# A change to a kernel

A Trainium2 kernel in raw Bass. Each change is traced through the code before it is run; then its result is given, and at the end why.

## The kernel

This version passes the check below. Parts that the changes do not touch are left out, as marked.

~~~python
from contextlib import ExitStack
import concourse.bass as bass
from concourse import mybir
P = 128
ACT = mybir.ActivationFunctionType
ALU = mybir.AluOpType
F32 = mybir.dt.float32
F16 = mybir.dt.float16
I32 = mybir.dt.int32
AX_X = mybir.AxisListType.X
EPS = 1e-5
Z_SCALE = 256.0
W_SCALE = 64.0
G_SCALE = 64.0
QKV_SCALE = Z_SCALE * W_SCALE
# ... lines 16 to 20 left out
    def __init__(self, base, front, layer=None):
        self.base, self.front, self.layer = base, front, layer
        self.static = layer is None
# ... lines 24 to 26 left out
        self.index = step.base + k
        self.parity = k % 2
        self.static = step.static
        self.exists = not step.static or 0 <= k < sequences * layers
        self.layer = k // sequences if step.static else step.layer
        self.sequence = self.index - self.layer * sequences
        self.first_two = step.static and k < 2
# ... lines 34 to 36 left out
def two_layers(nc, x, cond_t, mask0_row, mask1_row, mask0_col, mask1_col, identity, indicators,
               columns, rows, w_in, w_emb, w_out, out):
    B, S, D = x.shape
    L = w_in.shape[0]
    TE = w_emb.shape[1]
    T, C, EC = S // P, D // P, TE // P
    DH = (32, 16)
    HEADS = [D // d for d in DH]
    HC = [P // d for d in DH]
    N = T * D
    LAST = B * L
# ... lines 48 to 52 left out
    with ctx:
        def sb(name, shape, dt=F32):
            return ctx.enter_context(nc.sbuf_tensor(name, shape, dt))
        def pair(name, shape, dt=F32):
            return [sb(f"{name}{i}", shape, dt) for i in range(2)]
        def bank(name):
            return ctx.enter_context(nc.psum_tensor(name, [P, 512], F32))
        def sem(name):
            return ctx.enter_context(nc.semaphore(name))
        x_all = sb("x_all", [P, B * N])
# ... lines 63 to 66 left out
        w_raw = [sb(f"w_raw{l}", [P, C * 3 * D]) for l in range(L)]
        wo_raw = [sb(f"wo_raw{l}", [P, C * D]) for l in range(L)]
        bo = 2 * D
        wemb = [sb(f"wemb{l}", [P, EC * 2 * D]) for l in range(L)]
        row_b = [sb(f"row_b{l}", [P, 3 * D]) for l in range(L)]
        w_hi = [sb(f"w_hi{l}", [P, C * 3 * D], F16) for l in range(L)]
        w_lo = [sb(f"w_lo{l}", [P, C * 3 * D], F16) for l in range(L)]
        w_tmp = sb("w_tmp", [P, C * 3 * D])
# ... lines 75 to 84 stand in the diff
        cond_s = sb("cond_s", [P, EC * B])
        cond_t2 = sb("cond_t2", [P, EC * B])
        film = sb("film", [P, 4 * B])
        item_col = [sb(f"item_col{l}", [P, B * 6]) for l in range(L)]
        m0c = sb("m0c", [P, B * T])
        m1c = sb("m1c", [P, B * T], I32)
        m0r = sb("m0r", [B, S])
        m1r = sb("m1r", [B, S], I32)
# ... lines 93 to 106 stand in the diff
        y_rsum, y_n = pair("y_rsum", [P, T * 16]), pair("y_n", [P, N])
        y_stats, y_mv, y_rstd = pair("y_stats", [P, T * 6]), pair("y_mv", [P, T * 2]), pair("y_rstd", [P, T])
        y_nm, y_shift, y_z = pair("y_nm", [P, T]), pair("y_shift", [P, T]), pair("y_z", [P, N])
        icol = pair("icol", [P, 2 * C])
        h, th, g = pair("h", [P, N]), pair("th", [P, N]), pair("g", [P, N])
        g_hi, g_lo = pair("g_hi", [P, N], F16), pair("g_lo", [P, N], F16)
        ps_zk = bank("ps_zk")
        ps_qv = [bank(f"ps_qv{t}") for t in range(T)]
        ps_eo = bank("ps_eo")
        ps_qy = bank("ps_qy")
        ps_att = bank("ps_att")
        ps_y = [bank(f"ps_y{t}") for t in range(T)]
        const_in, cond_in, col_in, mask_in = map(sem, ("const_in", "cond_in", "col_in", "mask_in"))
        w_in_s = [sem(f"w_in{l}") for l in range(L)]
        w_late_in = [sem(f"w_late_in{l}") for l in range(L)]
        x_in = [sem(f"x_in{i}") for i in range(2)]
        m_row_in = [sem(f"m_row_in{i}") for i in range(2)]
        mask_rows_made, mask_rows_out = sem("mask_rows_made"), sem("mask_rows_out")
        ln_b_ready, w_scaled, w_hi_made, w_ready = map(sem, ("ln_b_ready", "w_scaled", "w_hi_made", "w_ready"))
        wo_scaled, wo_hi_made, wo_ready = map(sem, ("wo_scaled", "wo_hi_made", "wo_ready"))
        rows_done, rows_made, rows_scaled, rows_split = map(sem, ("rows_done", "rows_made", "rows_scaled", "rows_split"))
        rows_ready, ck_done, ck_made, ck_ready = map(sem, ("rows_ready", "ck_done", "ck_made", "ck_ready"))
        film_done, film_made, film_mixed, item_col_ready = map(
            sem, ("film_done", "film_made", "film_mixed", "item_col_ready"))
# ... lines 131 to 138 stand in the diff
        q_max_ready, q_sub_ready, v_ready, eq_ready = map(sem, ("q_max_ready", "q_sub_ready", "v_ready", "eq_ready"))
        turned_done, ek_row_ready, eq_t_ready = map(sem, ("turned_done", "ek_row_ready", "eq_t_ready"))
        k_rsum_ready, att_done, att_s_ready, att_t_done, att_t_ready = map(
# ... lines 142 to 149 stand in the diff
        block = ctx.enter_context(nc.Block())
        def wait_apart(engine, item, *waits):
            if not item.static:
                for _, value in waits:
                    engine.compute_val(value)
                engine.wait_ge(waits[0][0], 1)
            for semaphore, value in waits:
                engine.wait_ge(semaphore, value)
        def steps(engine, run):
            for front in range(0, 6):
                run(Step(0, front))
            with engine.Fori(6, B - 1, 2) as r:
                for u in range(2):
                    run(Step(r, u, 0))
            for front in range(B, B + 6):
                run(Step(0, front))
# ... lines 166 to 172 stand in the diff
        def part(tile, i, width=D):
            return tile[:, i * width:(i + 1) * width]
        @block.sync
        def _(sp):
# ... lines 177 to 180 left out
            sp.dma_start(m1r[:, :], mask1_row).then_inc(mask_in, 16)
            sp.dma_start(row_b[0][:, :], rows[0].partition_broadcast(P)).then_inc(w_in_s[0], 16)
            sp.wait_ge(mask_rows_made, L)
            for l in range(L):
# ... lines 185 to 191 stand in the diff
                        sp.wait_ge(k_add_ready, j - 1)
                    row = mask_dram[m.layer, m.sequence] if m.static else mask_dram[m.layer, bass.ds(m.sequence, 1), :].rearrange("a n -> (a n)")
                    sp.dma_start(m_row[p][:, :], row.partition_broadcast(P)).then_inc(m_row_in[p], 16)
                if s.static and s.front == 2:
                    with sp.Fori(2, B - 1, 2) as b:
                        for u in range(2):
                            sp.wait_ge(x_in[u], 8 * b)
                            sp.dma_start(x_all[:, bass.ds((b + u) * N, N)].rearrange("p (a t f) -> p a t f", a=1, t=T),
                                         x_dram[:, bass.ds(b + u, 1)]).then_inc(x_in[u], 16)
                if done.exists and done.layer == 1:
                    sp.wait_ge(x_new, done.index + 1)
# ... lines 203 to 208 left out
        def _(act):
            act.dma_start(x_all[:, 0:N].rearrange("p (t f) -> p t f", t=T), x_dram[:, 0]).then_inc(x_in[0], 16)
            act.dma_start(ident[:, :], identity).then_inc(const_in, 16)
            act.dma_start(head_ind[:, :], indicators).then_inc(const_in, 16)
            act.dma_start(x_all[:, N:2 * N].rearrange("p (t f) -> p t f", t=T), x_dram[:, 1]).then_inc(x_in[1], 16)
# ... lines 214 to 216 left out
            for l in range(L):
                if l:
                    act.dma_start(w_raw[l][:, :].rearrange("p (c n) -> p c n", c=C),
                                  w_in[l].rearrange("(c p) n -> p c n", p=P)).then_inc(w_in_s[l], 16)
                    act.dma_start(row_b[l][:, :], rows[l].partition_broadcast(P)).then_inc(w_in_s[l], 16)
# ... lines 222 to 226 left out
            nc.scalar.activation(cond_t2[:, :], cond[:, :], ACT.Tanh, scale=0.5).then_inc(cond_tanh, 1)
            def z_high(a):
                j, p = a.index, a.parity
                act.wait_ge(zt_done, j + 1)
                if not a.first_two:
                    act.wait_ge(qv_done[T - 1], j - 1)
                nc.scalar.activation(z_hi[p][:, :], ps_zk[:, :], ACT.Copy, scale=Z_SCALE).then_inc(z_hi_ready, 1)
            def exps_turned(a):
                j, p = a.index, a.parity
                act.wait_ge(turned_done, j + 1)
                if not a.first_two:
                    act.wait_ge(y_done, j - 1)
                nc.scalar.activation(ek_row[p][:, :], ps_eo[:, :], ACT.Copy).then_inc(ek_row_ready, 1)
                nc.scalar.activation(eq_t[p][:, :], ps_qy[:, :], ACT.Copy).then_inc(eq_t_ready, 1)
            def exp_k(a):
                j, p = a.index, a.parity
                act.wait_ge(k_neg_ready, j + 1)
                if not a.first_two:
                    act.wait_ge(turned_done, j - 1)
                    act.wait_ge(k_rsum_ready, j - 1)
                for c in range(C):
                    last = nc.scalar.activation(part(ek[p], c), part(k_neg[p], c), ACT.Exp, scale=-1.0,
                                                bias=k_neg_max[p][:, c:c + 1], accum_out=k_sum[p][:, c:c + 1])
                last.then_inc(ek_ready, 1)
            def exp_q(a):
                j, p = a.index, a.parity
                act.wait_ge(q_sub_ready, T * j + T)
                if not a.first_two:
                    act.wait_ge(turned_done, j - 1)
                nc.scalar.activation(eq[p][:, :], q_sub[p][:, :], ACT.Exp, scale=1.0 / QKV_SCALE).then_inc(eq_ready, 1)
            def condition(a):
                j, p = a.index, a.parity
                act.wait_ge(yzt_done, j + 1)
# ... lines 260 to 262 left out
                for c in range(C):
                    last = nc.scalar.activation(part(h[p], c), part(ps_qy, c), ACT.Identity,
                                                scale=icol[p][:, 2 * c:2 * c + 1], bias=icol[p][:, 2 * c + 1:2 * c + 2])
                last.then_inc(h_ready, 1)
                act.wait_ge(h_ready, j + 1)
                nc.scalar.activation(th[p][:, :], h[p][:, :], ACT.Tanh, scale=0.5).then_inc(th_ready, 1)
            def g_high(a):
                j, p = a.index, a.parity
                act.wait_ge(g_ready, j + 1)
                if not a.first_two:
                    act.wait_ge(o_done, j - 1)
                nc.scalar.activation(g_hi[p][:, :], g[p][:, :], ACT.Copy, scale=G_SCALE).then_inc(g_hi_ready, 1)
            def att_turned(a):
                j, p = a.index, a.parity
                act.wait_ge(att_t_done, j - B + 1)
# ... lines 278 to 294 stand in the diff
                    exp_q(pr)
            steps(act, step)
        @block.gpsimd
        def _(pool):
            pool.wait_ge(neg_half_made, 1)
            def indicators_in_place():
                pool.wait_ge(const_in, 32)
                first = 0
                for l in range(L):
                    for p in range(2):
                        for c in range(C):
                            base = c * (P + HC[l]) + P
# ... lines 307 to 318 stand in the diff
                    pool.wait_ge(ck_ready, a.layer + 1)
                free = [] if a.first_two else [(k_neg_ready, j - 1)]
                wait_apart(pool, a, (m_row_in[p], 8 * (j - p) + 16), *free)
                for c in range(C):
                    last = pool.tensor_scalar(part(k_add[p], c), m_row[p][:, :], ck[a.layer][:, c:c + 1], 1.0,
                                              ALU.add, ALU.mult)
                last.then_inc(k_add_ready, 1)
            def v_columns(a):
# ... lines 327 to 329 left out
                if not a.first_two:
                    pool.wait_ge(v_ready, T * (j - 1))
                first = a.sequence * 6 + 2 * C
                pool.tensor_copy(vcol[p][:, :], item_col[a.layer][:, bass.ds(first, T)]).then_inc(vcol_ready, 1)
            def ab_columns(a):
                j, p = a.index, a.parity
                if a.starts_layer:
                    pool.wait_ge(item_col_ready, a.layer + 1)
                if not a.first_two:
                    pool.wait_ge(h_ready, j - 1)
                pool.tensor_copy(icol[p][:, :], item_col[a.layer][:, bass.ds(a.sequence * 6, 2 * C)])\
# ... lines 341 to 359 stand in the diff
                    k_addend(m)
# ... lines 361 to 369 stand in the diff
            vec = nc.vector
            def constants():
                vec.memset(neg_half[:, :], -0.5).then_inc(neg_half_made, 1)
                vec.memset(sel_q[:, :], 0.0)
                vec.memset(sel_o[:, :], 0.0).then_inc(sel_cleared, 1)
                dve.wait_ge(sel_cleared, 1)
                for r in (0, 32):
                    vec.memset(sel_q[r:r + 1, :], Z_SCALE)
# ... lines 378 to 407 left out
            def layer_weights(l):
# ... lines 409 to 411 left out
                W = 3 * D
# ... lines 413 to 419 left out
                vec.tensor_tensor(w_lo[l][:, :], w_tmp[:, :], w_hi[l][:, :], ALU.subtract).then_inc(w_ready, 1)
            def out_weights(l):
                dve.wait_ge(w_late_in[l], 32)
                dve.wait_ge(w_ready, l + 1)
                vec.tensor_scalar(w_tmp[:, 0:C * D], wo_raw[l][:, :], W_SCALE, None, ALU.mult).then_inc(wo_scaled, 1)
# ... lines 425 to 427 left out
                vec.tensor_tensor(wo_lo[l][:, :], w_tmp[:, 0:C * D], wo_hi[l][:, :], ALU.subtract).then_inc(wo_ready, 1)
            def k_bias(l, bank):
                dve.wait_ge(ck_done, l + 1)
                vec.tensor_tensor(ck[l][:, :], bank[:, 0:C], col[:, 18 * l + 4:18 * l + 6], ALU.add).then_inc(ck_made, 1)
                dve.wait_ge(ck_made, l + 1)
                vec.tensor_scalar(ck[l][:, :], ck[l][:, :], QKV_SCALE, None, ALU.mult).then_inc(ck_ready, 1)
            def row_biases(l, bank):
# ... lines 435 to 451 stand in the diff
                vec.scalar_tensor_tensor(cond_s[:, :], cond_t2[:, :], 1.0, cond[:, :], ALU.add, ALU.mult)\
                   .then_inc(cond_silu, 1)
            def film_columns(l, bank, first):
                base = 18 * l
                dve.wait_ge(film_done, l + 1)
                if l:
                    dve.wait_ge(item_col_ready, l)
                for e in range(2 * C):
                    last = vec.tensor_scalar(film[:, e * B:(e + 1) * B], bank[:, first + e * B:first + (e + 1) * B], 0.5,
                                             col[:, base + 6 + e:base + 7 + e], ALU.mult, ALU.add)
                last.then_inc(film_made, 1)
                dve.wait_ge(film_made, l + 1)
                it = item_col[l][:, :].rearrange("p (b k) -> p k b", k=6)
                for c in range(C):
                    l2w, l2b = col[:, base + 10 + c:base + 11 + c], col[:, base + 12 + c:base + 13 + c]
                    vec.tensor_scalar(it[:, 2 * c, :], film[:, c * B:(c + 1) * B], 1.0, l2w, ALU.add, ALU.mult)
                    last = vec.tensor_scalar(it[:, 2 * c + 1, :], film[:, c * B:(c + 1) * B], 1.0, l2b, ALU.add, ALU.mult)
                last.then_inc(film_mixed, 1)
                dve.wait_ge(film_mixed, l + 1)
                for c in range(C):
# ... lines 472 to 478 stand in the diff
                else:
                    dve.wait_ge(x_new, j - B + 1)
# ... lines 481 to 502 stand in the diff
                vec.scalar_tensor_tensor(z_lo[p][:, :], ps_zk[:, :], Z_SCALE, z_hi[p][:, :], ALU.mult, ALU.subtract)\
                   .then_inc(z_lo_ready, 1)
            def k_shift(a):
                j, p = a.index, a.parity
                free = [] if a.first_two else [(ek_ready, j - 1)]
                wait_apart(dve, a, (k_done, j + 1), (k_add_ready, j + 1), *free)
                for c in range(C):
                    last = vec.tensor_tensor_reduce(out=part(k_neg[p], c), in0=part(ps_zk, c), in1=part(k_add[p], c),
# ... lines 511 to 538 stand in the diff
                    dve.wait_ge(y_done, j - 1)
                for c in range(C):
                    base = c * (P + HC[l])
                    dst = att_e[l][p][:, base:base + P] if l == 0 else part(att_s[p], c, P)
# ... lines 543 to 563 stand in the diff
                j, p = a.index, a.parity
                dve.wait_ge(y_n_ready, j + 1)
# ... lines 566 to 578 stand in the diff
                vec.scalar_tensor_tensor(g[p][:, :], th[p][:, :], 1.0, h[p][:, :], ALU.add, ALU.mult).then_inc(g_ready, 1)
            def g_low(a):
                j, p = a.index, a.parity
                dve.wait_ge(g_hi_ready, j + 1)
                vec.scalar_tensor_tensor(g_lo[p][:, :], g[p][:, :], G_SCALE, g_hi[p][:, :], ALU.mult, ALU.subtract)\
                   .then_inc(g_lo_ready, 1)
            def residual(a):
                j = a.index
                dve.wait_ge(o_done, j + 1)
                xs = x_all[:, bass.ds(a.sequence * N, N)]
                vec.scalar_tensor_tensor(xs, ps_eo[:, :], 1.0 / OUT_SCALE, xs, ALU.mult, ALU.add).then_inc(x_new, 1)
            constants()
            ln_bias(0)
# ... lines 592 to 638 stand in the diff
            mm, turn = nc.tensor.matmul, nc.tensor.transpose
            W = 3 * D
            def row_bias_products(l, bank):
# ... lines 642 to 648 stand in the diff
                last.then_inc(rows_done, 1)
# ... lines 650 to 656 stand in the diff
                                  ln_b[l][:, c * P:c * P + 1], start=(c == 0), stop=(c == C - 1))
                last.then_inc(ck_done, 1)
            def film_products(l, bank, first):
                pe.wait_ge(w_late_in[l], 32)
# ... lines 661 to 668 left out
            def turn_z(a):
                j, p = a.index, a.parity
                pe.wait_ge(z_ready, j + 1)
                if not (a.static and a.index == 0):
                    pe.wait_ge(k_neg_ready, j)
                for c in range(C):
                    for t in range(T):
                        last = turn(ps_zk[:, c * S + t * P:c * S + (t + 1) * P],
                                    z[p][:, t * D + c * P:t * D + (c + 1) * P], ident[:, :])
                last.then_inc(zt_done, 1)
            def project_k(a):
# ... lines 680 to 683 left out
                for d in range(C):
                    n = 0
                    for c in range(C):
                        for w, zz in ((w_hi, z_hi), (w_hi, z_lo), (w_lo, z_hi)):
                            last = mm(part(ps_zk, d), w[l][:, c * W + d * P:c * W + (d + 1) * P], part(zz[p], c),
# ... lines 689 to 709 stand in the diff
                pe.wait_ge(ek_ready, j + 1)
                if not a.first_two:
                    pe.wait_ge(x_new, j - 1)
                for t in range(T):
                    for c in range(C):
                        turn(ps_eo[:, t * D + c * P:t * D + (c + 1) * P],
                             ek[p][:, c * S + t * P:c * S + (t + 1) * P], ident[:, :])
                pe.wait_ge(eq_ready, j + 1)
# ... lines 718 to 723 left out
                last.then_inc(turned_done, 1)
            def attend(a):
                j, p, l = a.index, a.parity, a.layer
                pe.wait_ge(ek_row_ready, j + 1)
# ... lines 728 to 736 stand in the diff
                        pe.wait_ge(att_t_ready, j - B)
                    else:
                        pe.wait_ge(att_s_ready, j)
                for c in range(C):
                    for t in range(T):
                        last = mm(part(ps_att, c, P), ek_row[p][:, t * D + c * P:t * D + (c + 1) * P],
                                  v[p][:, t * D + c * P:t * D + (c + 1) * P], start=(t == 0), stop=(t == T - 1))
                last.then_inc(att_done, 1)
            def turn_att(a):
                j, p = a.index, a.parity
                pe.wait_ge(att_s_ready, j + 1)
                for c in range(C):
                    last = turn(part(ps_att, C + c, P), part(att_s[p], c, P), ident[:, :])
                last.then_inc(att_t_done, 1)
            def attention_out(a):
                j, p, l = a.index, a.parity, a.layer
                E = P + HC[l]
                pe.wait_ge(eq_t_ready, j + 1)
                if l == 0:
                    pe.wait_ge(att_s_ready, j + 1)
                else:
                    pe.wait_ge(att_t_ready, j - B + 1)
                if a.static and a.index == 0:
                    pe.wait_ge(ind_made, 1)
                    pe.wait_ge(film_made, 1)
                else:
                    pe.wait_ge(y_n_ready, j)
                for t in range(T):
                    for c in range(C):
                        last = mm(part(ps_y[t], c, E), eq_t[p][:, c * S + t * P:c * S + (t + 1) * P],
                                  part(att_e[l][p], c, E), start=True, stop=True)
                last.then_inc(y_done, 1)
            def turn_y(a):
                j, p = a.index, a.parity
                pe.wait_ge(y_z_ready, j + 1)
# ... lines 772 to 777 left out
                last.then_inc(yzt_done, 1)
            def project_out(a):
                j, p, l = a.index, a.parity, a.layer
                pe.wait_ge(g_lo_ready, j + 1)
                if a.starts_layer:
                    pe.wait_ge(wo_ready, l + 1)
                if a.next_exists:
                    pe.wait_ge(ek_row_ready, j + 2)
                for t in range(T):
                    n = 0
                    for c in range(C):
                        for gg, w in ((g_hi, wo_hi), (g_hi, wo_lo), (g_lo, wo_hi)):
# ... lines 790 to 796 stand in the diff
            pe.wait_ge(const_in, 32)
            def step(s):
                tz, pr, aa, o = (at(s, back) for back in range(1, 5))
                if pr.exists:
                    project_k(pr)
                if aa.exists:
                    turn_exps(aa)
                if pr.exists:
                    project_qv(pr, 0)
                if o.exists:
# ... lines 807 to 827 stand in the diff
def kernel(**inputs):
    import numpy as np
    import concourse.bacc as bacc
    from concourse.bass_utils import run_bass_kernel_spmd as run
    f = {n: np.asarray(a) for n, a in inputs.items()}
    P, B, S = 128, f["x"].shape[0], f["x"].shape[1]
    names = [dict(lw="L0_cond_ln_w", lb="L0_cond_ln_b", q="L0_cond_Wq", bq="L0_cond_bq", k="L0_cond_Wk", bk="L0_cond_bk",
                  v="L0_cond_Wv", bv="L0_cond_bv", e="L0_cond_W_emb", be="L0_cond_b_emb", l2w="L0_cond_ln2_w",
                  l2b="L0_cond_ln2_b", o="L0_cond_W_out", bo="L0_cond_b_out"),
             dict(lw="L1_cond_norm_scale", lb="L1_cond_norm_bias", q="L1_cond_Wq", bq="L1_cond_bq", k="L1_cond_Wk",
                  bk="L1_cond_bk", v="L1_cond_Wv", bv="L1_cond_bv", e="L1_cond_film_emb_W", be="L1_cond_film_emb_b",
                  l2w="L1_cond_film_norm_scale", l2b="L1_cond_film_norm_bias", o="L1_cond_film_out_W",
                  bo="L1_cond_film_out_b")]
# ... lines 841 to 868 left out
~~~

## The check

Each version is built for the chip and then run in the instruction-level simulator with its race detector on. The run must end, and the outputs must be finite and agree with the reference within bounds. A version can fail by a data race, a semaphore race, a deadlock, NaN or inf, wrong values, a read of memory that it has not written, or a refusal by the build. The simulator fills memory that was never written with NaN and refuses most reads of bytes that still belong to an earlier tile.

## Change 1, to the kernel above

~~~diff
--- before.py
+++ after.py
@@ -75,10 +75,9 @@
         wo_hi = [sb(f"wo_hi{l}", [P, C * D], F16) for l in range(L)]
         wo_lo = [sb(f"wo_lo{l}", [P, C * D], F16) for l in range(L)]
         ln_b = [sb(f"ln_b{l}", [P, C * P]) for l in range(L)]
-        cv = [sb(f"cv{l}", [P, D]) for l in range(L)]
         ck = [sb(f"ck{l}", [P, C]) for l in range(L)]
-        bias_hi_lo = [sb(f"bias_hi_lo{l}", [64, 2 * D], F16) for l in range(L)]
-        bias_tmp = sb("bias_tmp", [64, 4 * D])
+        bias_hi_lo = [sb(f"bias_hi_lo{l}", [64, 3 * D], F16) for l in range(L)]
+        bias_row, bias_tmp = sb("bias_row", [64, 3 * D]), sb("bias_tmp", [64, 3 * D])
         sel_q = sb("sel_q", [64, P], F16)
         sel_o = sb("sel_o", [64, P], F16)
         cond = sb("cond", [P, EC * B])
@@ -93,14 +92,13 @@
         m_add = [sb(f"m_add{l}", [B, S]) for l in range(L)]
         neg_half = sb("neg_half", [P, T])
         x_stats, x_mv, x_rstd = pair("x_stats", [P, T * 6]), pair("x_mv", [P, T * 2]), pair("x_rstd", [P, T])
-        x_ve, y_ve = pair("x_ve", [P, T]), pair("y_ve", [P, T])
+        x_ve, y_ve, x_nm, x_shift = (pair(n, [P, T]) for n in ("x_ve", "y_ve", "x_nm", "x_shift"))
         z, z_hi, z_lo = pair("z", [P, N]), pair("z_hi", [P, N], F16), pair("z_lo", [P, N], F16)
         m_row, k_add = pair("m_row", [P, S]), pair("k_add", [P, C * S])
         k_neg, k_neg_max, k_sum = pair("k_neg", [P, C * S]), pair("k_neg_max", [P, C]), pair("k_sum", [P, C])
         ek, ek_row = pair("ek", [P, C * S]), pair("ek_row", [P, N])
         q_max, q_sub, eq = pair("q_max", [P, T * 16]), pair("q_sub", [P, N]), pair("eq", [P, N])
         eq_t, v = pair("eq_t", [P, C * S]), pair("v", [P, N])
-        v_sum = pair("v_sum", [P, T])
         vcol = pair("vcol", [P, T])
         k_rsum, att_s = pair("k_rsum", [P, C]), pair("att_s", [P, C * P])
         att_e = [pair(f"att_e{l}_", [P, C * (P + HC[l])]) for l in range(L)]
@@ -131,8 +129,8 @@
         cond_tanh, cond_silu, vmask_made = map(sem, ("cond_tanh", "cond_silu", "vmask_made"))
         neg_half_made, sel_cleared, sel_made, ind_made, block_mask_made = map(
             sem, ("neg_half_made", "sel_cleared", "sel_made", "ind_made", "block_mask_made"))
-        x_bn, x_stats_ready, x_ve_ready, x_rstd_ready, z_ready = map(
-            sem, ("x_bn", "x_stats_ready", "x_ve_ready", "x_rstd_ready", "z_ready"))
+        x_bn, x_stats_ready, x_powered, x_shift_ready, z_ready = map(
+            sem, ("x_bn", "x_stats_ready", "x_powered", "x_shift_ready", "z_ready"))
         zt_done, z_hi_ready, z_lo_ready = map(sem, ("zt_done", "z_hi_ready", "z_lo_ready"))
         k_done, k_add_ready, k_neg_ready, ek_ready = map(sem, ("k_done", "k_add_ready", "k_neg_ready", "ek_ready"))
         qv_done = [sem(f"qv{t}_done") for t in range(T)]
@@ -142,8 +140,8 @@
             sem, ("k_rsum_ready", "att_done", "att_s_ready", "att_t_done", "att_t_ready"))
         y_done, y_rsum_ready, y_n_ready, y_bn, y_stats_ready = map(
             sem, ("y_done", "y_rsum_ready", "y_n_ready", "y_bn", "y_stats_ready"))
-        y_ve_ready, y_rstd_ready, y_shift_ready, y_z_ready, yzt_done = map(
-            sem, ("y_ve_ready", "y_rstd_ready", "y_shift_ready", "y_z_ready", "yzt_done"))
+        y_powered, y_shift_ready, y_z_ready, yzt_done = map(
+            sem, ("y_powered", "y_shift_ready", "y_z_ready", "yzt_done"))
         vcol_ready, icol_ready, h_ready, th_ready, g_ready, g_hi_ready, g_lo_ready = map(
             sem, ("vcol_ready", "icol_ready", "h_ready", "th_ready", "g_ready", "g_hi_ready", "g_lo_ready"))
         o_done, x_new, out_out = map(sem, ("o_done", "x_new", "out_out"))
@@ -166,7 +164,7 @@
             with engine.Fori(B + 6, LAST - 1, 2) as r:
                 for u in range(2):
                     run(Step(r, u, 1))
-            for front in range(LAST, LAST + 6):
+            for front in range(LAST, LAST + 4):
                 run(Step(0, front))
         def at(step, back):
             return Item(step, back, B, L)
@@ -185,7 +183,7 @@
                 sp.dma_start(mask_dram[l], m_add[l][:, :]).then_inc(mask_rows_out, 16)
             sp.wait_ge(mask_rows_out, 16 * L)
             def step(s):
-                m, done = at(s, 1), at(s, 5)
+                m, done = at(s, 1), at(s, 4)
                 if m.exists:
                     j, p = m.index, m.parity
                     if not m.first_two:
@@ -278,17 +276,42 @@
                 dst = att_e[1][p][:, :].rearrange("p (c n) -> p c n", c=C)[:, :, 0:P]
                 nc.scalar.activation(dst, ps_att[:, C * P:2 * C * P].rearrange("p (c n) -> p c n", c=C), ACT.Copy)\
                   .then_inc(att_t_ready, 1)
+            def normalise(a):
+                j, p = a.index, a.parity
+                act.wait_ge(x_shift_ready, j + 1)
+                if not a.first_two:
+                    act.wait_ge(zt_done, j - 1)
+                for t in range(T):
+                    last = nc.scalar.activation(part(z[p], t), x_all[:, bass.ds(a.sequence * N + t * D, D)], ACT.Identity,
+                                                scale=x_rstd[p][:, t:t + 1], bias=x_shift[p][:, t:t + 1])
+                last.then_inc(z_ready, 1)
+            def v_masked(a, t):
+                j, p = a.index, a.parity
+                act.wait_ge(qv_done[t], j + 1)
+                if t == 0:
+                    act.wait_ge(vcol_ready, j + 1)
+                    if not a.first_two:
+                        act.wait_ge(att_done, j - 1)
+                nc.scalar.activation(part(v[p], t), ps_qv[t][:, D:2 * D], ACT.Copy, scale=vcol[p][:, t:t + 1])\
+                  .then_inc(v_ready, 1)
             def step(s):
                 tz, pr, aa, o = at(s, 1), at(s, 2), at(s, 3), at(s, 4)
+                if tz.exists:
+                    normalise(tz)
                 if aa.exists:
                     exps_turned(aa)
                 if pr.exists:
                     exp_k(pr)
                 if o.exists:
                     condition(o)
-                    g_high(o)
+                if pr.exists:
+                    v_masked(pr, 0)
                 if aa.exists and aa.layer == 1:
                     att_turned(aa)
+                if o.exists:
+                    g_high(o)
+                if pr.exists:
+                    v_masked(pr, 1)
                 if tz.exists:
                     z_high(tz)
                 if pr.exists:
@@ -307,12 +330,19 @@
                             last = pool.tensor_copy(att_e[l][p][:, base:base + HC[l]], head_ind[:, first:first + HC[l]])
                     first += HC[l]
                 last.then_inc(ind_made, 1)
+            def scale_and_shift(a, mv, ve, nm, rstd, shift, powered, done):
+                j, p = a.index, a.parity
+                pool.tensor_scalar(ve[p][:, :], mv[p][:, 1:2 * T:2], EPS, 1.0, ALU.add, ALU.mult)
+                pool.tensor_scalar(nm[p][:, :], mv[p][:, 0:2 * T:2], -1.0, 0.0, ALU.mult, ALU.add).then_inc(powered, 1)
+                pool.wait_ge(powered, 2 * j + 1)
+                pool.tensor_tensor(rstd[p][:, :], ve[p][:, :], neg_half[:, :], ALU.pow).then_inc(powered, 1)
+                pool.wait_ge(powered, 2 * j + 2)
+                pool.tensor_tensor(shift[p][:, :], nm[p][:, :], rstd[p][:, :], ALU.mult).then_inc(done, 1)
             def x_scale(a):
                 j, p = a.index, a.parity
-                pool.wait_ge(x_ve_ready, j + 1)
-                if not a.first_two:
-                    pool.wait_ge(z_ready, j - 1)
-                pool.tensor_tensor(x_rstd[p][:, :], x_ve[p][:, :], neg_half[:, :], ALU.pow).then_inc(x_rstd_ready, 1)
+                free = [] if a.first_two else [(z_ready, j - 1)]
+                wait_apart(pool, a, (x_stats_ready, j + 1), *free)
+                scale_and_shift(a, x_mv, x_ve, x_nm, x_rstd, x_shift, x_powered, x_shift_ready)
             def k_addend(a):
                 j, p = a.index, a.parity
                 if a.starts_layer:
@@ -341,19 +371,19 @@
                     .then_inc(icol_ready, 1)
             def y_normalise(a):
                 j, p = a.index, a.parity
-                pool.wait_ge(y_ve_ready, j + 1)
-                if not a.first_two:
-                    pool.wait_ge(yzt_done, j - 1)
-                pool.tensor_tensor(y_rstd[p][:, :], y_ve[p][:, :], neg_half[:, :], ALU.pow).then_inc(y_rstd_ready, 1)
-                pool.wait_ge(y_rstd_ready, j + 1)
-                pool.tensor_tensor(y_shift[p][:, :], y_nm[p][:, :], y_rstd[p][:, :], ALU.mult).then_inc(y_shift_ready, 1)
+                free = [] if a.first_two else [(yzt_done, j - 1)]
+                wait_apart(pool, a, (y_stats_ready, j + 1), *free)
+                scale_and_shift(a, y_mv, y_ve, y_nm, y_rstd, y_shift, y_powered, y_shift_ready)
                 wait_apart(pool, a, (y_shift_ready, j + 1))
                 for t in range(T):
                     last = pool.tensor_scalar(part(y_z[p], t), part(y_n[p], t), y_rstd[p][:, t:t + 1],
                                               y_shift[p][:, t:t + 1], ALU.mult, ALU.add)
                 last.then_inc(y_z_ready, 1)
             def step(s):
-                f, m, nm = at(s, 0), at(s, 1), at(s, 3)
+                f, m, o = at(s, 0), at(s, 1), at(s, 4)
+                if o.exists:
+                    y_normalise(o)
+                    ab_columns(o)
                 if f.exists:
                     x_scale(f)
                 if m.exists:
@@ -361,9 +391,6 @@
                     v_columns(m)
                 if s.static and s.front == 1:
                     indicators_in_place()
-                if nm.exists:
-                    ab_columns(nm)
-                    y_normalise(nm)
             steps(pool, step)
         @block.vector
         def _(dve):
@@ -435,17 +462,14 @@
                 dve.wait_ge(rows_done, l + 1)
                 if l:
                     dve.wait_ge(rows_ready, l)
-                vec.tensor_tensor(cv[l][:, :], bank[:, D:2 * D], row_b[l][:, D:2 * D], ALU.add)
-                vec.tensor_tensor(bias_tmp[:, 0:D], bank[0:64, 0:D], row_b[l][0:64, 0:D], ALU.add).then_inc(rows_made, 1)
+                vec.tensor_tensor(bias_row[:, 0:2 * D], bank[0:64, :], row_b[l][0:64, 0:2 * D], ALU.add)
+                vec.tensor_copy(bias_row[:, 2 * D:3 * D], row_b[l][0:64, bo:bo + D]).then_inc(rows_made, 1)
                 dve.wait_ge(rows_made, l + 1)
-                vec.tensor_scalar(cv[l][:, :], cv[l][:, :], QKV_SCALE, None, ALU.mult)
-                vec.tensor_scalar(bias_tmp[:, D:2 * D], bias_tmp[:, 0:D], W_SCALE, None, ALU.mult)
-                vec.tensor_scalar(bias_tmp[:, 2 * D:3 * D], row_b[l][0:64, bo:bo + D], W_SCALE, None, ALU.mult)\
-                   .then_inc(rows_scaled, 1)
+                vec.tensor_scalar(bias_tmp[:, :], bias_row[:, :], W_SCALE, None, ALU.mult).then_inc(rows_scaled, 1)
                 dve.wait_ge(rows_scaled, l + 1)
-                vec.tensor_copy(bias_hi_lo[l][:, :], bias_tmp[:, D:3 * D]).then_inc(rows_split, 1)
+                vec.tensor_copy(bias_hi_lo[l][:, :], bias_tmp[:, :]).then_inc(rows_split, 1)
                 dve.wait_ge(rows_split, l + 1)
-                vec.tensor_tensor(bias_hi_lo[l][32:64, :], bias_tmp[32:64, D:3 * D], bias_hi_lo[l][32:64, :],
+                vec.tensor_tensor(bias_hi_lo[l][32:64, :], bias_tmp[32:64, :], bias_hi_lo[l][32:64, :],
                                   ALU.subtract).then_inc(rows_ready, 1)
             def silu_cond():
                 dve.wait_ge(cond_tanh, 1)
@@ -472,7 +496,7 @@
                     last = vec.tensor_tensor(it[:, 2 * c + 1, :], it[:, 2 * c + 1, :],
                                              film[:, (C + c) * B:(C + c + 1) * B], ALU.add)
                 last.then_inc(item_col_ready, 1)
-            def stats(a):
+            def x_statistics(a):
                 j, p = a.index, a.parity
                 if a.layer == 0:
                     dve.wait_ge(x_in[p], 8 * (j - p) + 16)
@@ -481,22 +505,13 @@
                 for t in range(T):
                     last = vec.bn_stats(x_stats[p][:, 6 * t:6 * t + 6], x_all[:, bass.ds(a.sequence * N + t * D, D)])
                 last.then_inc(x_bn, 1)
-                wait_apart(dve, a, (x_bn, j + 1))
+            def x_aggregate(a):
+                j, p = a.index, a.parity
+                free = [] if a.first_two else [(x_shift_ready, j - 1)]
+                wait_apart(dve, a, (x_bn, j + 1), *free)
                 for t in range(T):
                     last = vec.bn_aggr(x_mv[p][:, 2 * t:2 * t + 2], x_stats[p][:, 6 * t:6 * t + 6])
                 last.then_inc(x_stats_ready, 1)
-                dve.wait_ge(x_stats_ready, j + 1)
-                vec.tensor_scalar(x_ve[p][:, :], x_mv[p][:, 1:2 * T:2], EPS, None, ALU.add).then_inc(x_ve_ready, 1)
-            def normalise(a):
-                j, p = a.index, a.parity
-                dve.wait_ge(x_rstd_ready, j + 1)
-                if not a.first_two:
-                    dve.wait_ge(zt_done, j - 1)
-                for t in range(T):
-                    last = vec.tensor_scalar(part(z[p], t), x_all[:, bass.ds(a.sequence * N + t * D, D)],
-                                             x_mv[p][:, 2 * t:2 * t + 1], x_rstd[p][:, t:t + 1],
-                                             ALU.subtract, ALU.mult)
-                last.then_inc(z_ready, 1)
             def z_low(a):
                 j, p = a.index, a.parity
                 dve.wait_ge(z_hi_ready, j + 1)
@@ -511,28 +526,27 @@
                                                     scale=-1.0 / QKV_SCALE, scalar=BIG, op0=ALU.add, op1=ALU.min,
                                                     accum_out=k_neg_max[p][:, c:c + 1])
                 last.then_inc(k_neg_ready, 1)
-            def q_shift_and_v(a, t):
+            def q_maximum(a, t):
                 j, p, l = a.index, a.parity, a.layer
                 dve.wait_ge(qv_done[t], j + 1)
-                if t == 0:
-                    dve.wait_ge(vcol_ready, j + 1)
-                    if not a.first_two:
-                        dve.wait_ge(eq_ready, j - 1)
-                        dve.wait_ge(att_done, j - 1)
+                q = ps_qv[t][:, 0:D].rearrange("p (h d) -> p h d", d=DH[l])
+                vec.tensor_reduce(q_max[p][:, t * 16:t * 16 + HEADS[l]], q, AX_X, ALU.max).then_inc(q_max_ready, 1)
+            def q_shift(a, t):
+                j, p, l = a.index, a.parity, a.layer
+                dve.wait_ge(q_max_ready, T * j + t + 1)
+                if t == 0 and not a.first_two:
+                    dve.wait_ge(eq_ready, j - 1)
                 q = ps_qv[t][:, 0:D].rearrange("p (h d) -> p h d", d=DH[l])
                 q_m = q_max[p][:, t * 16:t * 16 + HEADS[l]]
-                vec.tensor_reduce(q_m, q, AX_X, ALU.max).then_inc(q_max_ready, 1)
-                vec.tensor_tensor_reduce(out=part(v[p], t), in0=ps_qv[t][:, D:2 * D], in1=cv[l][:, :],
-                                         scale=vcol[p][:, t:t + 1], scalar=0.0, op0=ALU.add, op1=ALU.add,
-                                         accum_out=v_sum[p][:, t:t + 1]).then_inc(v_ready, 1)
-                dve.wait_ge(q_max_ready, T * j + t + 1)
                 vec.tensor_tensor(part(q_sub[p], t).rearrange("p (h d) -> p h d", d=DH[l]), q,
                                   q_m.unsqueeze(2).to_broadcast([P, HEADS[l], DH[l]]), ALU.subtract)\
                    .then_inc(q_sub_ready, 1)
+            def k_sums(a):
+                j, p = a.index, a.parity
+                dve.wait_ge(ek_ready, j + 1)
+                vec.reciprocal(k_rsum[p][:, :], k_sum[p][:, :]).then_inc(k_rsum_ready, 1)
             def att_scale(a):
                 j, p, l = a.index, a.parity, a.layer
-                dve.wait_ge(ek_ready, j + 1)
-                vec.reciprocal(k_rsum[p][:, :], k_sum[p][:, :]).then_inc(k_rsum_ready, 1)
                 dve.wait_ge(k_rsum_ready, j + 1)
                 dve.wait_ge(att_done, j + 1)
                 if not a.first_two:
@@ -543,21 +557,27 @@
                     last = vec.scalar_tensor_tensor(dst, part(ps_att, c, P), k_rsum[p][:, c:c + 1],
                                                     block_mask[l][:, :], ALU.mult, ALU.mult)
                 last.then_inc(att_s_ready, 1)
+            def y_views(a):
+                W = P + HC[a.layer]
+                y = [ps_y[t][:, 0:C * W].rearrange("p (c n) -> p c n", c=C) for t in range(T)]
+                r = [y_rsum[a.parity][:, t * 16:t * 16 + HEADS[a.layer]].rearrange("p (c n) -> p c n", c=C)
+                     for t in range(T)]
+                return [v[:, :, 0:P] for v in y], [v[:, :, P:W] for v in y], r
+            def y_sums(a):
+                dve.wait_ge(y_done, a.index + 1)
+                _, sums, r = y_views(a)
+                for t in range(T):
+                    last = vec.reciprocal(r[t], sums[t])
+                last.then_inc(y_rsum_ready, 1)
             def y_divide(a):
                 j, p, l = a.index, a.parity, a.layer
-                W = P + HC[l]
-                dve.wait_ge(y_done, j + 1)
-                r = [y_rsum[p][:, t * 16:t * 16 + HEADS[l]].rearrange("p (c n) -> p c n", c=C) for t in range(T)]
-                y = [ps_y[t][:, 0:C * W].rearrange("p (c n) -> p c n", c=C) for t in range(T)]
-                for t in range(T):
-                    last = vec.reciprocal(r[t], y[t][:, :, P:W])
-                last.then_inc(y_rsum_ready, 1)
+                y, _, r = y_views(a)
                 dve.wait_ge(y_rsum_ready, j + 1)
                 if not a.first_two:
                     dve.wait_ge(y_z_ready, j - 1)
                 for t in range(T):
                     last = vec.tensor_tensor(part(y_n[p], t).rearrange("p (c h d) -> p c h d", c=C, d=DH[l]),
-                                             y[t][:, :, 0:P].rearrange("p c (h d) -> p c h d", d=DH[l]),
+                                             y[t].rearrange("p c (h d) -> p c h d", d=DH[l]),
                                              r[t].unsqueeze(3).to_broadcast([P, C, HC[l], DH[l]]), ALU.mult)
                 last.then_inc(y_n_ready, 1)
             def y_statistics(a):
@@ -566,13 +586,12 @@
                 for t in range(T):
                     last = vec.bn_stats(y_stats[p][:, 6 * t:6 * t + 6], part(y_n[p], t))
                 last.then_inc(y_bn, 1)
+            def y_aggregate(a):
+                j, p = a.index, a.parity
                 wait_apart(dve, a, (y_bn, j + 1))
                 for t in range(T):
                     last = vec.bn_aggr(y_mv[p][:, 2 * t:2 * t + 2], y_stats[p][:, 6 * t:6 * t + 6])
                 last.then_inc(y_stats_ready, 1)
-                dve.wait_ge(y_stats_ready, j + 1)
-                vec.tensor_scalar(y_nm[p][:, :], y_mv[p][:, 0:2 * T:2], -1.0, None, ALU.mult)
-                vec.tensor_scalar(y_ve[p][:, :], y_mv[p][:, 1:2 * T:2], EPS, None, ALU.add).then_inc(y_ve_ready, 1)
             def gate(a):
                 j, p = a.index, a.parity
                 dve.wait_ge(th_ready, j + 1)
@@ -592,47 +611,57 @@
             mask_rows()
             layer_weights(0)
             def step(s):
-                f, tz, pr, aa, o, done = (at(s, back) for back in range(6))
-                if done.exists:
-                    residual(done)
+                f, tz, pr, aa, o = (at(s, back) for back in range(5))
                 if pr.exists:
                     k_shift(pr)
                 if f.exists:
-                    stats(f)
+                    x_statistics(f)
+                if aa.exists:
+                    k_sums(aa)
+                if f.exists:
+                    x_aggregate(f)
                 if s.static and s.front == 0:
                     k_bias(0, ps_y[0])
                     row_biases(0, ps_att)
                     block_masks()
                     value_masks()
                 if pr.exists:
-                    q_shift_and_v(pr, 0)
+                    q_maximum(pr, 0)
+                    q_shift(pr, 0)
                 if aa.exists:
                     att_scale(aa)
                 if o.exists:
                     gate(o)
+                if pr.exists:
+                    q_maximum(pr, 1)
+                if o.exists:
                     g_low(o)
-                if pr.exists:
-                    q_shift_and_v(pr, 1)
-                if f.exists:
-                    normalise(f)
+                if aa.exists:
+                    y_sums(aa)
+                if pr.exists:
+                    q_shift(pr, 1)
+                if aa.exists:
+                    y_divide(aa)
                 if tz.exists:
                     z_low(tz)
                 if aa.exists:
-                    y_divide(aa)
                     y_statistics(aa)
+                if o.exists:
+                    residual(o)
+                if aa.exists:
+                    y_aggregate(aa)
                 if s.static and s.front == 2:
                     silu_cond()
                     out_weights(0)
                     film_columns(0, ps_y[0], 0)
-                if s.static and s.front == 3:
                     layer_weights(1)
                     ln_bias(1)
+                if s.static and s.front == 3:
+                    row_biases(1, ps_att)
                 if s.static and s.front == 4:
-                    row_biases(1, ps_att)
-                if s.static and s.front == 5:
                     k_bias(1, ps_att)
+                    film_columns(1, ps_att, 64)
                     out_weights(1)
-                    film_columns(1, ps_att, 64)
             steps(dve, step)
         @block.tensor
         def _(pe):
@@ -642,7 +671,7 @@
                 pe.wait_ge(w_in_s[l], 32)
                 pe.wait_ge(ln_b_ready, l + 1)
                 if l:
-                    pe.wait_ge(att_s_ready, 2)
+                    pe.wait_ge(att_s_ready, 1)
                 for c in range(C):
                     last = mm(bank[:, :], ln_b[l][:, c * P:(c + 1) * P], w_raw[l][:, c * W + D:(c + 1) * W],
                               start=(c == 0), stop=(c == C - 1))
@@ -650,7 +679,7 @@
             def k_bias_products(l, bank):
                 if l:
                     pe.wait_ge(rows_ready, l + 1)
-                    pe.wait_ge(att_s_ready, 3)
+                    pe.wait_ge(att_s_ready, 2)
                 for d in range(C):
                     for c in range(C):
                         last = mm(bank[:, d:d + 1], w_raw[l][:, c * W + d * P:c * W + (d + 1) * P],
@@ -689,21 +718,24 @@
                                       start=(n == 0), stop=(n == 3 * C - 1))
                             n += 1
                 last.then_inc(k_done, 1)
-            def project_qv(a, t):
+            def project_qv(a, t, between=None):
                 j, p, l = a.index, a.parity, a.layer
                 if a.starts_layer and t == 0:
                     pe.wait_ge(rows_ready, l + 1)
                     pe.wait_ge(sel_made, 1)
                 if not (a.static and a.index == 0):
                     pe.wait_ge(q_sub_ready, T * (j - 1) + t + 1)
+                    pe.wait_ge(v_ready, T * (j - 1) + t + 1)
                 n = 0
                 for c in range(C):
                     for zz, w in ((z_hi, w_hi), (z_hi, w_lo), (z_lo, w_hi)):
                         last = mm(ps_qv[t][:, :], zz[p][:, c * S + t * P:c * S + (t + 1) * P], w[l][:, c * W + D:(c + 1) * W],
                            start=(n == 0), stop=(n == 3 * C - 1))
                         if n == 0:
-                            mm(ps_qv[t][:, 0:D], sel_q[:, :], bias_hi_lo[l][:, 0:D], start=False, stop=False)
+                            mm(ps_qv[t][:, :], sel_q[:, :], bias_hi_lo[l][:, 0:2 * D], start=False, stop=False)
                         n += 1
+                    if c == 0 and between:
+                        between()
                 last.then_inc(qv_done[t], 1)
             def turn_exps(a):
                 j, p = a.index, a.parity
@@ -728,9 +760,9 @@
                 pe.wait_ge(v_ready, T * j + T)
                 if a.static and a.index == 0:
                     pe.wait_ge(rows_ready, 1)
+                elif a.static and a.index == 1:
+                    pe.wait_ge(rows_ready, 2)
                 elif a.static and a.index == 2:
-                    pe.wait_ge(rows_ready, 2)
-                elif a.static and a.index == 3:
                     pe.wait_ge(item_col_ready, 2)
                 if not (a.static and a.index == 0):
                     if a.after_layer1:
@@ -790,7 +822,7 @@
                             mm(part(ps_eo, t), gg[p][:, c * S + t * P:c * S + (t + 1) * P], part(w[l], c),
                                start=(n == 0), stop=False)
                             n += 1
-                    last = mm(part(ps_eo, t), sel_o[:, :], bias_hi_lo[l][:, D:2 * D], start=False, stop=True)
+                    last = mm(part(ps_eo, t), sel_o[:, :], bias_hi_lo[l][:, 2 * D:3 * D], start=False, stop=True)
                 last.then_inc(o_done, 1)
             row_bias_products(0, ps_att)
             k_bias_products(0, ps_y[0])
@@ -807,21 +839,22 @@
                     turn_y(o)
                 if aa.exists:
                     attend(aa)
-                if pr.exists:
-                    project_qv(pr, 1)
-                if aa.exists and aa.layer == 1:
+                turns = aa.exists and aa.layer == 1
+                if pr.exists:
+                    project_qv(pr, 1, (lambda: turn_att(aa)) if turns else None)
+                elif turns:
                     turn_att(aa)
-                if tz.exists:
-                    turn_z(tz)
                 if s.static and s.front == 2:
                     film_products(0, ps_y[0], 0)
                 if aa.exists:
                     attention_out(aa)
+                if tz.exists:
+                    turn_z(tz)
                 if o.exists:
                     project_out(o)
+                if s.static and s.front == 3:
+                    row_bias_products(1, ps_att)
                 if s.static and s.front == 4:
-                    row_bias_products(1, ps_att)
-                if s.static and s.front == 5:
                     k_bias_products(1, ps_att)
                     film_products(1, ps_att, 64)
             steps(pe, step)
~~~

### Trace

1. The hunks, in order.
- SBUF: `cv`, `v_sum` go; `bias_hi_lo` widens to 3D; `bias_row` is new, `bias_tmp` becomes [64, 3D]; `x_nm`, `x_shift` are new.
- Semaphores: `x_powered`, `x_shift_ready`, `y_powered` replace the `*_ve_ready` and `*_rstd_ready` ones.
- Drain: last fronts are LAST..LAST+3; sp stores at back 4.
- ACT: gains `normalise` (x_all to z) and `v_masked` (ps_qv to v), with a new order.
- Pool: `scale_and_shift` for x and y; `y_normalise` and `ab_columns` move to back 4.
- DVE: row biases cover q, v, o; stats are split; `q_maximum`, `q_shift`, `k_sums`, `y_sums` are separate; residual moves to back 4; layer-1 preparation comes one front earlier.
- PE: thresholds on `att_s_ready`; bias over the whole ps_qv bank; `turn_att` inside `project_qv`; `turn_z` later; layer-1 products on ps_att at fronts 3 and 4.

2. Sizes. The row-bias matmul fills a 512-column bank from `w_raw[..., D:3D]`, so 2D = 512, D = 256, and C = 2. The code's hard-coded t = 0, 1 and `LAST` layout go with T = 2. Per partition the named buffers change by -2048 (cv), +1024 (bias_hi_lo), -1024 (bias_tmp), +3072 (bias_row), and a few tens of bytes: about +1 KiB. B is not printed, so no total can be formed.

3. V bias arithmetic. Formerly v = (ps + QKV_SCALE*bias)*vcol. Now `sel_q` holds Z_SCALE in rows 0 and 32, and `bias_hi_lo` holds W_SCALE*bias high part at row 0 and remainder at row 32. Their product adds 256*64*bias = QKV_SCALE*bias. The first matmul has `start=True` over all 512 columns; the bias has `start=False` over the same columns, so it adds. Output bias is read at `2 * D:3 * D`, where `bias_row` put `row_b[..., bo:bo + D]` with bo = 2D. The numbers agree.

4. Can `row_biases(1)` overwrite the shared temporaries early? It waits `rows_ready` 1, which follows the last read of `bias_tmp`; `bias_row` was read earlier, before `rows_scaled`. The addition reads from partition 0, the subtraction from 32 in both inputs, so quadrants match.

5. x normalisation. shift = -mean*rstd and z = x*rstd + shift, same value as before. `x_powered` for j = 0: nm gives 1, wait 1, pow gives 2, wait 2. For j = 7: waits 15 and 16. Only Pool increments it, once between waits. The ve instruction has no increment, but each Q7 core finishes ve before its own nm, on the same partitions, so reaching 2j+1 covers ve.

6. Reuse of the x pairs. `x_aggregate(j)` waits `x_shift_ready` j-1, so item j-2 has been read from x_mv and x_nm; Pool then waits `x_stats_ready` j+1, carrying that order. rstd and shift are overwritten after `z_ready` j-1, i.e. ACT has finished item j-2. z is overwritten after `zt_done` j-1. ACT's new reads of x_all inherit the DMA or `x_new` order through statistics, `x_stats_ready` and `x_shift_ready`; residual of the same item follows `o_done`, which lies behind that read.

7. Reuse of the y pairs. Does `y_aggregate(j)` clobber y_mv under Pool? `y_divide(j)` waited `y_z_ready` j-1, after Pool's reads for j-2, and precedes it in DVE data order. y_rstd and y_shift are safe because `y_stats_ready` j+1 comes behind the same wait.

8. v. ACT writes v[p] after `att_done` j-1; vcol is ordered by `vcol_ready` j+1 and released by `v_ready` T*(j-1). PE waits both `q_sub_ready` and `v_ready` at T*(j-1)+t+1 before refilling ps_qv[t]: for j = 1 that is 1 and 2. The removed DVE waits on `vcol_ready` and `att_done` reappear in `v_masked`.

9. Bank sharing. Are ACT's v read and DVE's q reads of ps_qv[t] ordered? Both start from `qv_done[t]` j+1; `v_masked` signals `v_ready`, which neither `q_maximum` nor `q_shift` waits for, nor the reverse. They are unordered reads of disjoint columns in one bank. The Trainium skill's PSUM page says that a ScalarE read with a VectorE read on the same bank and quadrant raises PSUM_COLLISION on silicon. The bytes are disjoint and neither access writes, so this is a fault only if the detector counts read pairs. In the other printed banks the two engines are ordered (z_low waits `z_hi_ready`), which gives no evidence of how it treats such pairs. This stays open.

10. Layer-1 preparation on ps_att. Front 3: att_scale(0) makes `att_s_ready` 1, PE row products, DVE `row_biases(1)`, `rows_ready` 2. Front 4: attend(1) waits `rows_ready` 2; att_scale(1) makes 2; k and film products; DVE makes `item_col_ready` 2. Front 5: attend(2) waits `item_col_ready` 2. `ln_bias(1)` now runs at front 2, before the PE wait at front 3. film_products' own waits and `layer_weights` are partly left out; their relative order is kept.

11. Deadlock, middle step s. PE: k(pr), exps(aa), qv0, turn_y(o), attend(aa), qv1 with turn_att(aa), attention_out(aa), turn_z(tz), project_out(o). turn_att needs att_scale(aa), which on DVE sits before `q_maximum(pr, 1)`. ACT att_turned needs only half of qv1, then g_high needs gate(o), already ahead of q_maximum 1. g_low needs g_high. y_sums needs attention_out, which needs att_turned. z_low needs z_high, which needs turn_z, whose `k_neg_ready` j comes from k_shift(pr) at the step's head. Residual needs project_out, which needs g_low. y_divide needs `y_z_ready` of aa-2, Pool's work in step s-1. No edge returns.

12. Ends. At front LAST+2, aa = LAST-1 and pr is absent, so `elif turns` runs turn_att. At LAST+3, o = LAST-1 gets residual and sp's store. At front 4, o = 0 is first; turn_exps(2) at front 5 waits `x_new` 1, supplied by residual(0) at front 4. Layer 1's `x_new` j-B+1 is four steps behind production, with B at least 8 from the loop shape.

13. ps_qv[1] accumulation broken by transposes: these write ps_att, another bank, so its written-bits are untouched. Operands: ACT's `[P,1]` scale and bias, and Pool's SBUF-only operands, are legal.

14. Forecast. No value error, cycle or missing order against a write was found. The riskiest access is ACT's read of `ps_qv[t][:, D:2 * D]` beside DVE's; its refill is closed by `pe.wait_ge(v_ready, T * (j - 1) + t + 1)`, but the read pair itself could be reported as a bank conflict. A pass is the likelier result, with B as the alternative.

Verdict before the run: it passes the check (chance of passing: 68 in 100).

### Result

The version failed with a data race.

~~~text
PsumBankConflict: PSUM bank conflict (core 0): Activation READ(ps_qv0) and the earlier DVE READ(ps_qv0) both use PSUM bank 1, partitions 0-31, and nothing orders them: the earlier instruction is DVE instruction #46 and engine Activation is only synchronized with DVE instructions through #41.
Prior Instruction I-1601 : DVE TensorReduce wait:S[qv0_done]>=1 out=[dt.float32@q_max0_set:[[32, 128], [1, 8]]] in=[dt.float32@ps_qv0_set:[[512, 128], [32, 8], [1, 32]]] op=AluOpType.max axis=AxisListType.X  update:S[q_max_ready]++1
Current Instruction I-245 : ACT Activation wait:S[vcol_ready]>=1 out=[dt.float32@v0_set:[[512, 128], [1, 256]]] in=[dt.float32@ps_qv0_set+256:[[512, 128], [1, 256]], 0, dt.float32@vcol0_set:[[2, 128], [1, 1]], 0] func=ActivationFunctionType.Copy  update:S[v_ready]++1
~~~

## Trying a fix

Step 9 names this pair: Activation I-245 is `v_masked` on `ps_qv0`, DVE I-1601 (#46) is `q_maximum`; both follow `qv_done`, and synchronization through #41 stops short. Waiting on `q_sub_ready` orders ACT after both DVE readers, for both values of `t`.

~~~diff
--- before.py
+++ after.py
@@ -288,5 +288,5 @@
             def v_masked(a, t):
                 j, p = a.index, a.parity
-                act.wait_ge(qv_done[t], j + 1)
+                act.wait_ge(q_sub_ready, T * j + t + 1)
                 if t == 0:
                     act.wait_ge(vcol_ready, j + 1)
~~~

The count T*j+t+1 follows `q_maximum` and `q_shift` of that bank, and carries the matrix order through `qv_done`. The new risk is a cycle: `q_shift(pr, 1)` stands behind `g_low` and `y_sums`, but ACT issues `g_high` and `att_turned` before `v_masked(pr, 1)`, so none closes. PE's refill still waits for both readers. A fault in left-out lines or later fronts may remain hidden; a pass is likely. Chance of passing: 85 in 100.

The patched version deadlocked.

~~~text
DeadlockException: Deadlock detected!
simulate(): machine quiescent with 9 timeline(s) still parked — deadlock:
  Core 0: DVE waits for ACT, ACT waits for PE, PE waits for DVE.
  The program has branches, so an instruction said to be still to come may never run.
  Core 0: DVE is stuck at I-1617 (TensorScalarPtr, kernel.py:518): z_hi_ready (Sem147) is 1 and must be >= 2. ACT I-249 (Activation, kernel.py:231) would add 1, but ACT is stuck at it; 14 more instructions would add to it.
  Core 0: ACT is stuck at I-249 (Activation, kernel.py:231): zt_done (Sem146) is 1 and must be >= 2. PE I-2655 (Matmult, kernel.py:705) would add 1, but comes 21 instructions after I-2633, where PE is stuck; 14 more instructions would add to it.
[cut]
~~~

### A second try, on top of the first

The first fault is gone: ACT has passed both `v_masked(pr, t)` and stands in `z_high`; a cycle that the race hid now shows. At front 2, DVE in `z_low` has `z_hi_ready` 1, needs 2; ACT has `zt_done` 1, needs 2, which PE's `turn_z(tz)` for item 1 adds, 21 instructions after its stop. The change put `turn_z` behind `film_products(0, ps_y[0], 0)`. PE's own line is cut; it likely waits there for `cond_silu`, which `silu_cond()` makes on DVE only after `z_low`. The repair tried here issues `turn_z` before those products. Moving only them keeps the change's `attention_out`, `turn_z` order; at front 2 item `aa` does not exist. The products for layer 1 already follow `turn_z`.

~~~diff
--- before.py
+++ after.py
@@ -845,10 +845,10 @@
                 elif turns:
                     turn_att(aa)
-                if s.static and s.front == 2:
-                    film_products(0, ps_y[0], 0)
                 if aa.exists:
                     attention_out(aa)
                 if tz.exists:
                     turn_z(tz)
+                if s.static and s.front == 2:
+                    film_products(0, ps_y[0], 0)
                 if o.exists:
                     project_out(o)
~~~

With `turn_z` first, `zt_done` reaches 2, `z_high` and `z_low` run, and DVE reaches `silu_cond`, then `film_columns`, which receives `film_done`. The first use of `ps_y[0]` by `attention_out` still comes a front later and waits `film_made` 1. No count or space changes. The cut message and the left-out waits of `film_products` leave some doubt, as do the later fronts, which this run never reached. Chance of passing: 83 in 100.

The patched version passed the check.

The run confirms both hunks together; the first alone deadlocked, the second alone was not run, and the patched version was not run on a chip. The patch cures both faults. It gives up the overlap of the ACT and DVE reads of one `ps_qv` bank, and `v_masked(pr, 1)` now also follows `g_low` and `y_sums`. That `film_products` waits for `cond_silu` remains a guess at left-out lines.

## Why change 1 failed

For the race, the rule is the one that the Trainium skill's PSUM page states: two engines may not touch one bank and quadrant at once, reads against reads included. Before the change DVE alone read both halves of `ps_qv[t]`, so no second reader existed. A chip would be harmed when the reads overlap, with wrong data mostly returned; this kernel on a chip is not run.

The second fault follows another rule: an engine issues its instructions in program order, so a wait that cannot yet be met also withholds the signals written behind it. If another engine needs such a signal before it can meet that wait, the engines stop for good. Before the change `turn_z` stood ahead of `film_products(0, ps_y[0], 0)`, so DVE could leave `z_low` and reach its preparation for front 2. The change swapped the two on PE and left that preparation behind `z_low`.

The trace in hindsight. Step 9 found the exact pair and cited the page that condemns it, then left it open: "a fault only if the detector counts read pairs". That discounted the page's own words, which include reads against reads. Step 14 then searched for "missing order against a write" and forecast a pass. The ordered pair noted in step 9, `z_low` behind `z_hi_ready`, is indeed no evidence either way, since `z_low` reads `z_hi` and needs that wait for its data.

Step 14 also found no cycle, and the first patch uncovered one. Step 1 lists "`turn_z` later", but step 11 follows only a middle step, where `film_products` does not occur, and step 10 says of the preparation that "their relative order is kept" without setting it against `turn_z`. Of the waits of `film_products` only the first, on `w_late_in[l]`, is printed, so the printed code could raise the suspicion at front 2 but not settle it.

Step 12 is loosely worded. Item B needs `x_new` 1 at front B, and `residual(0)` runs at front 4, so the margin is B - 4 steps, not a fixed four. The byte count in step 2 and the counts in step 8 hold, but `LAST`, which is `B * L`, gives no evidence for the T of step 2.

To carry over. When a change moves part of a PSUM bank's evacuation to a second engine, check that a wait, or a chain of waits, orders the two readers wherever they touch the same quadrant; a shared wait on the matmul does not order them, and disjoint columns do not keep them apart. When a change reorders an engine's work, trace the static fronts with their one-time preparation for cycles, not only a middle step.
